# A change to a kernel

A Trainium2 kernel in raw Bass. Each change is traced through the code before it is run; then its result is given, and at the end why.

## The inputs

From the reference program:

~~~python
kernel_name = 'mk_xattn_seq_d1_seqx_r8_48d724'
~~~

The reference program's inputs, by name, type and shape:

~~~text
x: float32 [8, 256, 128]
ctx_768: float32 [8, 1601, 96]
L0_xattn_wq1: float32 [128, 1024]
L0_xattn_wk1: float32 [128, 1024]
L0_xattn_wv1: float32 [128, 1024]
L0_xattn_wo1: float32 [1024, 128]
L0_xattn_bo1: float32 [128]
L0_xattn_g1: float32 [128]
L0_xattn_b1: float32 [128]
L0_xattn_wq2: float32 [128, 1024]
L0_xattn_wk2: float32 [96, 1024]
L0_xattn_wv2: float32 [96, 1024]
L0_xattn_wo2: float32 [1024, 128]
L0_xattn_bo2: float32 [128]
L0_xattn_g2: float32 [128]
L0_xattn_b2: float32 [128]
L0_xattn_w_ff1: float32 [128, 1024]
L0_xattn_b_ff1: float32 [1024]
L0_xattn_w_ff2: float32 [512, 128]
L0_xattn_b_ff2: float32 [128]
L0_xattn_g3: float32 [128]
L0_xattn_b3: float32 [128]
~~~

## The kernel

This version passes the check below. Parts that the changes do not touch are left out, as marked.

~~~python
from contextlib import ExitStack
import concourse.bass as bass
from concourse import mybir
F32 = mybir.dt.float32
F32R = mybir.dt.float32r
ACT = mybir.ActivationFunctionType
ALU = mybir.AluOpType
AX = mybir.AxisListType
P = 128
AUG = 96
EPS = 1e-5
PAIR = 2
NSB = 3
NPS = 4
LEAD_PE = 3
LEAD_ACT = 2
LEAD_DVE = 1
class Shapes:
    def __init__(self, x, ctx, wq, wff1):
        self.B, self.SQ, self.D = x.shape
        _, self.SK, self.DC = ctx.shape
# ... lines 22 to 44 left out
        self.ahead = ahead
        self.nq = nq
        self.mx_groups = mx_groups
# ... lines 48 to 56 left out
class Pair:
    def __init__(self, b, bs, hp, np_):
        self.b, self.bs, self.hp, self.np_ = b, bs, hp, np_
        self.g = b * np_ + hp
    def next(self, n, last_b):
        if self.hp + n < self.np_:
            return Pair(self.b, self.bs, self.hp + n, self.np_)
        if last_b:
            return None
        return Pair(self.b + 1, self.bs + 1, self.hp + n - self.np_, self.np_)
def build(nc, x, ctx, w, out):
    sh = Shapes(x, ctx, w["wq1"], w["w_ff1"])
    B, SQ, D, H, NP_, QT, W, CT, DC = sh.B, sh.SQ, sh.D, sh.H, sh.NP, sh.QT, sh.W, sh.CT, sh.DC
    NSLAB, HC, FC, HD = sh.NSLAB, sh.HC, sh.FC, sh.HD
# ... lines 71 to 75 left out
    SELF = Stage("self", QT, [P] * QT, P, P, 4, 4, 2, 0, [0, 1, 2, 0, 1, 2, 0, 1])
    CROSS = Stage("cross", CT, [P] * (CT - 1) + [sh.CLAST], DC + 1, DC, 2, 4, 16, 4,
                  [t % NSB for t in range(CT)] + [(t + 1) % NSB for t in range(CT)])
    STAGES = (SELF, CROSS)
    with ExitStack() as stack:
# ... lines 81 to 85 left out
        xs = sb("xs", [P, NSLAB, D])
        z = sb("z", [P, 2, 4, D])
# ... lines 88 to 98 left out
        bo = sb("bo", [P, 3, D])
        bff1 = sb("bff1", [P, 2 * FC])
        raw = sb("raw", [P, 3, HD])
        wo = sb("wo", [P, HC, D])
        wt = sb("wt", [P, 3, HC, P])
        a_hi = sb("a_hi", [P, H, P], F32R)
        a_lo = sb("a_lo", [P, H, P], F32R)
        bm = sb("bm", [P, H, D + 2])
# ... lines 107 to 110 left out
        craw = sb("craw", [P, CT, DC])
        ct_hi = sb("ct_hi", [DC + 1, 2, SKP], F32R)
        ct_lo = sb("ct_lo", [DC + 1, 2, SKP], F32R)
        cn_hi = sb("cn_hi", [P, 2, CT, DC + 2], F32R)
        cn_lo = sb("cn_lo", [P, 2, CT, DC + 2], F32R)
# ... lines 116 to 124 left out
        o_sum = sb("o_sum", [P, QT, D])
        o_sb = sb("o_sb", [P, PAIR, QT, D])
        w1_hi = sb("w1_hi", [P, 2 * sh.FF], F32R)
        w1_lo = sb("w1_lo", [P, 2 * sh.FF], F32R)
        w2 = sb("w2", [P, FC, D])
        banks = [stack.enter_context(nc.psum_tensor(f"bank{i}", [P, 512], F32)) for i in range(8)]
        s_ps = banks[0:3]
        u_ps = banks[3]
        mx_ps = banks[4:6]
# ... lines 134 to 140 stand in the diff
            sem(n) for n in ("x_in", "x0_in", "bias_in", "consts", "ctx_in", "stored"))
        w_in = [sem(f"w{c}_in") for c in "qkv"]
        wo_in, ff_in, mt_made, mt_step, bias_added = (
            sem(n) for n in ("wo_in", "ff_in", "mt_made", "mt_step", "bias_added"))
        w_ready, w_hi, w_act, w_dve, bm_set, ones_set = (
            sem(n) for n in ("w_ready", "w_hi", "w_act", "w_dve", "bm_set", "ones_set"))
        wff_ready, wff_hi, wff_lo = sem("wff_ready"), sem("wff_hi"), sem("wff_lo")
        LN = ("var_ready", "rstd_made", "stat_step", "row_step", "z_made", "zt_ready")
        S = {}
        for st in STAGES:
            S[st.name] = {n: sem(f"{st.name}_{n}") for n in (
                "scores_ready", "exp_done", "plo_done", "pv_done", "q_ready", "qhi_done", "qlo_done",
                "mx_ready", "mx_read", "negm_ready", "u_copied", "out_ready", "rden_made",
                "out_read", "half_added", "pair_added", "batch_added", "zhi_done", "zlo_done", "chi_done", "vhi_done",
                "vlo_done") + LN}
        for st in STAGES:
            S[st.name]["mrow_in"] = [sem(f"{st.name}_mrow_in{k}") for k in range(st.nq)]
        FFN = {n: sem(f"ff_{n}") for n in LN}
# ... lines 159 to 161 left out
        def pairs(eng, st, body):
            def batch(b, bs, last):
                for hp in range(NP_):
                    body(Pair(b, bs, hp, NP_), last)
            batch(0, 0, False)
            with eng.Fori(0, (B - 2) // 2) as i:
                for k in range(2):
                    batch(i * 2 + (1 + k), 1 + k, False)
            batch(B - 1, B - 1, True)
        def ahead_pairs(st):
            return [Pair(0, 0, n, NP_) for n in range(st.ahead)]
        def tile_ahead(st, pr, t, n, last):
            nxt = pr.next((t + n) // st.nt, last)
            return (nxt, (t + n) % st.nt) if nxt else None
        def first_tiles(st, n):
            return [(Pair(0, 0, i // st.nt, NP_), i % st.nt) for i in range(n)]
        def needs_prep(st, pr, last):
# ... lines 179 to 184 stand in the diff
            steps = [[] for _ in range(st.nt)]
            nxt = pr.next(st.ahead, last)
            prep = needs_prep(st, pr, last)
            if st is SELF:
                before = pr.next(st.ahead - 1, last)
                if before:
                    steps[0].append(("mx", (before, range(1, 2))))
                if nxt:
                    steps[0].append(("q", None))
                steps[0].append(("scale", 2))
                if nxt:
                    steps[1].append(("mx", (nxt, range(0, 1))))
                if prep:
                    steps[1].append(("z", None))
                steps[1].append(("out", None))
                return steps, nxt
            first = isinstance(pr.g, int) and pr.g == 0
            n0, n1 = (7, CT) if first else (1, 9) if prep else (1, CT)
            if first:
                for k in range(6):
                    steps[k].append(("mx", (pr.next(1, last), share(k, 6))))
            if nxt:
                steps[n0 - 1].append(("q", None))
                for k in range(n0, n1):
                    steps[k].append(("mx", (nxt, share(k - n0, n1 - n0))))
            steps[2].append(("out", None))
            steps[3].append(("scale", 1))
            if prep:
                steps[4].append(("z", None))
                for k in range(4):
                    steps[9 + k].append(("prep", range(k, k + 1)))
            return steps, nxt
        CGROUPS = [range(0, 4), range(4, 8), range(8, 12), range(12, CT)]
# ... lines 218 to 224 stand in the diff
            return sum(by_act(i) for i in range(fill + 1))
        def dve_count(fill):
            return fill + 1 - act_count(fill)
        def width(n):
            return (len(CGROUPS[n]) - 1) * P + (sh.CLAST if n == len(CGROUPS) - 1 else P)
        def heads(t, half, odd, c):
            return t[:, 8 * half + odd:8 * half + odd + 7:2, 0:c]
        def fill_bank(fill):
            return s_ps[fill % NSB]
        def fill_view(fill, c, rows=P):
            return fill_bank(fill)[0:rows, 0:4 * c].rearrange("p (h c) -> p h c", h=4)
        t_ps = [s_ps[2], u_ps, o_ps, m_ps]
        gate_ps = [s_ps[0], mx_ps[0]]
        lin_ps = [s_ps[1], mx_ps[1]]
        ff2_ps = [s_ps[2], u_ps]
        def ffx(c):
            t = wt[:, 0:2].rearrange("p a c d -> p (a c d)") if c % 2 == 0 else raw[:, 1:3].rearrange("p a c -> p (a c)")
# ... lines 242 to 249 left out
        def mrows(sp, st):
            s = S[st.name]
            def row(pr):
                if st is SELF:
                    sp.wait_ge(s["mx_read"], mx_count(st, pr) + st.mx_groups)
# ... lines 255 to 260 left out
            def body(pr, last):
                if st is CROSS and pr.hp == 0 and not last:
# ... lines 263 to 265 left out
                nxt = pr.next(st.ahead, last)
                if nxt:
                    row(nxt)
            for pr in ahead_pairs(st):
# ... lines 270 to 272 left out
        def _(sp):
            for i, n in enumerate(("wq1", "wk1", "wv1")):
                sp.dma_start(raw[:, i, :], w[n]).then_inc(w_in[i], 16)
            sp.dma_start(wo[:], w["wo1"].rearrange("(c p) d -> p c d", p=P)).then_inc(wo_in, 16)
            sp.dma_start(xs[:, QT:], x[1:B].rearrange("b (t p) d -> p (b t) d", p=P)).then_inc(x_in, 16)
            load_context(sp, 0)
            sp.wait_ge(w_ready, 6)
            for i, n in enumerate(("wq2", "wk2", "wv2")):
                sp.dma_start(raw[0:w[n].shape[0], i, :], w[n]).then_inc(w_in[i], 16)
            sp.wait_ge(w_ready, NWG)
            sp.dma_start(wo[:], w["wo2"].rearrange("(c p) d -> p c d", p=P)).then_inc(wo_in, 16)
            mrows(sp, SELF)
            sp.wait_ge(w_ready, NWG + 6)
# ... lines 286 to 306 left out
        def _(pool):
# ... lines 308 to 312 left out
            def add_pairs(st):
# ... lines 314 to 316 left out
                def body(pr, last):
                    if st is CROSS and needs_prep(st, pr, last):
                        if not (isinstance(pr.b, int) and pr.b == 0):
                            pool.wait_ge(s["pv_done"], pr.b * (NP_ * CT))
# ... lines 321 to 323 left out
                    if last and st is SELF and pr.hp == 5:
                        power(S["cross"], 0, 0, QT)
                    if last and st is CROSS and pr.hp == NP_ - 1:
                        for c in range(3):
                            power(FFN, c, c % 2, 4)
                    pool.wait_ge(s["out_read"], pr.g + 1)
                    if pr.hp == 0:
                        if not (isinstance(pr.b, int) and pr.b == 0):
                            pool.wait_ge(s["batch_added"], pr.b)
                        n = STAGES.index(st)
                        before = bo[:, n:n + 1, :].to_broadcast([P, QT, D])
# ... lines 335 to 350 left out
            g.memset(bm[:], 0.0).then_inc(bm_set, 1)
            pool.wait_ge(bm_set, 1)
            g.memset(bm[AUG:AUG + 1, :, D:D + 1], 1.0).then_inc(bm_set, 1)
            g.memset(ct_hi[AUG:AUG + 1].bitcast(F32), 1.0).then_inc(ones_set, 1)
            pool.wait_ge(ones_set, 1)
            g.memset(cn_hi[:, :, :, DC:DC + 2].bitcast(F32), 1.0).then_inc(ones_set, 1)
            g.memset(cn_lo[:, :, :, DC:DC + 2].bitcast(F32), 0.0).then_inc(ones_set, 1)
            pool.wait_ge(consts, 5)
            power(S["self"], 0, 0, QT)
            pool.wait_ge(bias_in, 64)
            add_pairs(SELF)
            pool.wait_ge(S["self"]["pair_added"], B * NP_)
            g.memset(bm[AUG:AUG + 1, :, 0:D], 0.0).then_inc(bm_set, 1)
            pool.wait_ge(bm_set, 3)
            add_pairs(CROSS)
            for c in range(4):
                if c == 0:
                    power(FFN, 3, 1, 4)
                pool.wait_ge(FFN["z_made"], c + 1)
                v = xs[:, 4 * c:4 * c + 4, :]
                g.tensor_tensor(out=v, in0=v, in1=bo[:, 2:3, :].to_broadcast([P, 4, D]),
                                op=ALU.add).then_inc(bias_added, 1)
        @block.scalar
        def _(act):
            def copy(dst, src):
                return nc.scalar.activation(dst, src, ACT.Copy)
            def context_groups(groups, b, kp):
                s = S["cross"]
                for n in groups:
                    fill = b * (16 * NP_ + 4) + n
# ... lines 381 to 389 stand in the diff
                    if i < 6 and by_act(fill):
                        m, k = i // 2, i % 2
                        c = P if m == 0 else rows
                        copy(wt[:, m, 4 * k:4 * k + 4, 0:c], fill_view(fill, c)).then_inc(w_act, 1)
# ... lines 394 to 403 stand in the diff
                        step()
            def scale_out(s, g):
                act.wait_ge(s["rden_made"], g + 1)
                act.wait_ge(s["pair_added"], count(g))
                for hh, bank in enumerate((o_ps, m_ps)):
                    for j in range(QT):
                        i = nc.scalar.activation(o_sb[:, hh, j, :], bank[:, j * (D + 2):j * (D + 2) + D], ACT.Copy,
                                                 scale=rden[:, QT * hh + j:QT * hh + j + 1])
                i.then_inc(s["out_read"], 1)
            def z_parts(st, b, kp):
                s = S[st.name]
                act.wait_ge(s["zt_ready"], b + 1)
                i = copy(zt_hi[:, kp, :], q_bank[st][:, 0:SQ])
                if st is SELF:
                    i = copy(zn_hi[:, kp, :, :], z[:, kp, 0:QT, :])
                i.then_inc(s["zhi_done"], 1)
            def attention(st):
                s = S[st.name]
                def queries(pr):
                    act.wait_ge(s["q_ready"], pr.g + 1)
                    copy(q_hi[0:st.qrows, pr.hp % st.nq, :], q_bank[st][0:st.qrows, :]).then_inc(s["qhi_done"], 1)
                def u_copy(g, k):
                    act.wait_ge(s["pv_done"], (g + 1) * st.nt)
                    act.wait_ge(s["out_ready"], count(g - 1))
                    copy(u_sb[0:st.drows, k, :], u_ps[0:st.drows, :]).then_inc(s["u_copied"], 1)
                def exponentials(pr, t):
# ... lines 430 to 432 left out
                    nc.scalar.activation(p_32[0:kr, k, :], s_ps[bank][0:kr, :], ACT.Exp, scale=SCALE)
                    nc.scalar.activation(p_hi[0:kr, k, :], s_ps[bank][0:kr, :], ACT.Exp,
                                         scale=SCALE).then_inc(s["exp_done"], 1)
                def body(pr, last):
                    steps, nxt = plan(st, pr, last)
                    for t in range(st.nt):
                        if t == 0 and not (isinstance(pr.g, int) and pr.g == 0):
                            u_copy(pr.g - 1, (pr.hp - 1) % 2)
                        ahead = tile_ahead(st, pr, t, LEAD_ACT, last)
                        if ahead:
                            exponentials(*ahead)
                        for what, arg in steps[t]:
                            if what == "z":
                                z_parts(st, pr.b + 1, (pr.bs + 1) % 2)
                            if what == "prep":
                                context_groups(arg, pr.b + 1, (pr.bs + 1) % 2)
                            if what == "q":
# ... lines 450 to 457 stand in the diff
                if st is SELF:
                    scale_out(s, B * NP_ - 2)
                u_copy(B * NP_ - 1, (NP_ - 1) % 2)
            for i in (1, 2, 3):
                act.dma_start(gcol[:, i - 1:i], w[f"g{i}"].rearrange("(p o) -> p o", o=1)).then_inc(gb_in[i - 1], 16)
# ... lines 463 to 465 left out
            for i, n in enumerate(("bo1", "bo2", "b_ff2")):
                act.dma_start(bo[:, i, :], w[n].rearrange("(o d) -> o d", o=1).to_broadcast([P, D])).then_inc(bias_in, 16)
# ... lines 468 to 470 left out
            weights(0, {Z_AFTER: z_first(SELF)})
            attention(SELF)
            weights(1, {LAST_AFTER: [lambda: scale_out(S["self"], B * NP_ - 1)], Z_AFTER: z_first(CROSS)})
            attention(CROSS)
            for k in range(2):
                act.wait_ge(wff_ready, k + 1)
                copy(w1_hi[:, k * 512:(k + 1) * 512], s_ps[k][:]).then_inc(wff_hi, 1)
            def high(c):
                act.wait_ge(FFN["zt_ready"], c + 1)
                copy(q_hi[:, c, :], t_ps[c][:]).then_inc(ffz_hi, 1)
            high(0)
            scale_out(S["cross"], B * NP_ - 1)
# ... lines 483 to 493 left out
        def _(dve):
            v = nc.vector
            def context_groups(groups, b, kp):
                s = S["cross"]
                for n in groups:
                    dve.wait_ge(s["chi_done"], b * 4 + n + 1)
                    cols = slice(CGROUPS[n][0] * P, CGROUPS[n][0] * P + width(n))
                    i = v.tensor_tensor(out=ct_lo[0:DC, kp, cols], in0=mx_ps[n % 2][0:DC, 0:width(n)],
                                        in1=ct_hi[0:DC, kp, cols].bitcast(F32), op=ALU.subtract)
# ... lines 503 to 511 stand in the diff
                            m, k = i // 2, i % 2
# ... lines 513 to 528 stand in the diff
                        step()
            def make_mt(parts):
                dve.wait_ge(consts, 3)
                for k, i in parts:
                    dve.wait_ge(gb_in[i], 32)
                    v.tensor_scalar(mt[:, k, :], fold[:], gcol[:, i:i + 1], None, ALU.mult).then_inc(mt_step, 1)
                for k, i in parts:
                    dve.wait_ge(mt_step, k + 1)
                    col = mt[:, k, AUG:AUG + 1]
                    if k == 1:
                        ins = v.memset(col, 0.0)
                    else:
                        ins = v.tensor_copy(col, bcol[:, i:i + 1])
                    ins.then_inc(mt_made, 1)
            def row_tiles(b):
                return [xs[:, bass.ds(b * QT + i, 1), :].rearrange("p o d -> p (o d)") for i in range(QT)]
            def ln_stats(s, tiles, c, k):
                n = len(tiles)
                for i in range(n):
                    v.bn_stats(stats[:, k, i, :], tiles[i]).then_inc(s["stat_step"], 1)
                dve.wait_ge(s["stat_step"], c * (2 * n) + n)
                v.tensor_copy(veps[:, k, 0:1], stats[:, k, 0, 0:1])
                for i in range(n):
                    v.bn_aggr(mv[:, k, i, :], stats[:, k, i, :]).then_inc(s["stat_step"], 1)
                dve.wait_ge(s["stat_step"], c * (2 * n) + 2 * n)
                v.tensor_scalar(veps[:, k, 0:n], mv[:, k, 0:n, 1], EPS, None, ALU.add).then_inc(s["var_ready"], 1)
# ... lines 555 to 562 left out
            def z_parts(st, b, kp):
                s = S[st.name]
# ... lines 565 to 567 left out
                if st is SELF:
# ... lines 569 to 571 left out
            def denominators(st, g):
                s = S[st.name]
                dve.wait_ge(s["out_ready"], g + 1)
                for hh, bank in enumerate((o_ps, m_ps)):
                    den = bank[:, 0:QT * (D + 2)].rearrange("p (j c) -> p j c", j=QT)[:, :, D:D + 1]
                    i = v.reciprocal(rden[:, QT * hh:QT * hh + QT].rearrange("p (j o) -> p j o", o=1), den)
                i.then_inc(s["rden_made"], 1)
            def add_batch(st, b):
                s = S[st.name]
                dve.wait_ge(s["pair_added"], (b + 1) * NP_)
                rows = xs[:, bass.ds(b * QT, QT), :]
                v.tensor_tensor(out=rows, in0=o_sum[:], in1=rows, op=ALU.add).then_inc(s["batch_added"], 1)
            def next_norm(st, hp, t):
                if st is SELF and (hp, t) == (6, 1):
                    ln_stats(S["cross"], row_tiles(0), 0, 0)
                if st is CROSS and hp == NP_ - 1:
                    if t == 4:
                        ln_stats(FFN, chunk_tiles(0), 0, 0)
                    if t == 5:
                        ln_stats(FFN, chunk_tiles(1), 1, 1)
                    if t == 6:
                        ln_rows(FFN, chunk_tiles(0), 0, 0)
                    if t == 7:
                        ln_rows(FFN, chunk_tiles(1), 1, 1)
                    if t == 8:
                        ln_stats(FFN, chunk_tiles(2), 2, 0)
            def attention(st):
                s = S[st.name]
                def queries(pr):
                    k = pr.hp % st.nq
                    dve.wait_ge(s["qhi_done"], pr.g + 1)
                    v.tensor_tensor(out=q_lo[0:st.qrows, k, :], in0=q_bank[st][0:st.qrows, :],
                                    in1=q_hi[0:st.qrows, k, :].bitcast(F32), op=ALU.subtract).then_inc(s["qlo_done"], 1)
                def maxima(pr, groups, mx=mx_banks[st]):
                    k = pr.hp % st.nq
                    for n in groups:
                        dve.wait_ge(s["mx_ready"], mx_count(st, pr) + n + 1)
                        if n == 0:
                            dve.wait_ge(s["mrow_in"][k], count(pr.g // st.nq * 64))
                        if st is SELF:
                            src = mx[n % len(mx)][:].rearrange("p (j k) -> p j k", j=QT)
                            v.tensor_reduce(negm[:, k, QT * n:QT * n + QT], src, AX.X, ALU.max,
                                            negate=True).then_inc(s["mx_read"], 1)
                        else:
                            v.tensor_reduce(mxp[:, k, n // 4, n % 4:n % 4 + 1], mx[n % len(mx)][:, 0:MXW[n % 4]],
                                            AX.X, ALU.max).then_inc(s["mx_read"], 1)
                    if st is CROSS and n == st.mx_groups - 1:
                        dve.wait_ge(s["mx_read"], mx_count(st, pr) + n + 1)
                        v.tensor_reduce(negm[:, k, :], mxp[:, k], AX.X, ALU.max, negate=True).then_inc(s["negm_ready"], 1)
# ... lines 621 to 625 left out
                def body(pr, last):
                    steps, nxt = plan(st, pr, last)
                    for t in range(st.nt):
                        ahead = tile_ahead(st, pr, t, LEAD_DVE, last)
                        if ahead:
                            low_part(*ahead)
                        for what, arg in steps[t]:
                            if what == "z":
                                z_parts(st, pr.b + 1, (pr.bs + 1) % 2)
                            if what == "prep":
                                context_groups(arg, pr.b + 1, (pr.bs + 1) % 2)
                            if what == "q":
                                queries(nxt)
                            if what == "mx":
                                maxima(*arg)
                            if what == "out" and not (isinstance(pr.g, int) and pr.g == 0):
                                denominators(st, pr.g - 1)
                        if t == 0 and pr.hp == 2 and not (isinstance(pr.b, int) and pr.b == 0):
                            add_batch(st, pr.b - 1)
                        if t == 1 and pr.hp == 1 and not last:
                            ln_stats(s, row_tiles(pr.b + 1), pr.b + 1, (pr.bs + 1) % 2)
                        if t == 1 and pr.hp == 2 and not last:
# ... lines 648 to 666 stand in the diff
            def chunk_tiles(c):
                return [xs[:, 4 * c + i, :] for i in range(4)]
            def feed_forward():
                for k in range(2):
                    dve.wait_ge(wff_hi, k + 1)
                    cols = slice(k * 512, (k + 1) * 512)
                    v.tensor_tensor(out=w1_lo[:, cols], in0=s_ps[k][:], in1=w1_hi[:, cols].bitcast(F32),
                                    op=ALU.subtract).then_inc(wff_lo, 1)
# ... lines 675 to 689 stand in the diff
                gated(3)
                ff_add(2)
                ff_add(3)
            def low(c):
                dve.wait_ge(ffz_hi, c + 1)
# ... lines 695 to 702 left out
                                           scalar=bff1[:, f:f + 1], in1=p_32[:, f % 2, :],
                                           op0=ALU.add, op1=ALU.mult).then_inc(act_done, 1)
            def ff_add(c):
                dve.wait_ge(ff2_ready, c + 1)
                dve.wait_ge(bias_added, c + 1)
# ... lines 708 to 716 stand in the diff
            dve.wait_ge(x_in, 16)
            attention(SELF)
            ln_rows(S["cross"], row_tiles(0), 0, 0)
            weights(1, {LAST_AFTER: [lambda: denominators(SELF, B * NP_ - 1)],
                        SUM_AFTER: [lambda: add_batch(SELF, B - 1)],
                        Z_AFTER: [lambda: z_parts(CROSS, 0, 0)]})
            dve.wait_ge(S["self"]["batch_added"], B)
            attention(CROSS)
            feed_forward()
        @block.tensor
        def _(pe):
            mm = nc.tensor.matmul
            def three(dst, k_hi, k_lo, m_hi, m_lo, first=True, last=True):
                mm(dst, k_hi, m_hi, start=first, stop=False)
                mm(dst, k_hi, m_lo, start=False, stop=False)
                return mm(dst, k_lo, m_hi, start=False, stop=last)
            def context_groups(groups, b, kp):
                s = S["cross"]
                for n in groups:
                    if n == 0:
                        pe.wait_ge(ctx_in, (b + 1) * 32)
                    fill = b * (16 * NP_ + 4) + n
                    pe.wait_ge(s["mx_read"], count(fill - 1))
                    for t in CGROUPS[n]:
# ... lines 741 to 758 stand in the diff
                    for step in after.get(i, ()):
                        step()
                for m in range(3):
                    pe.wait_ge(w_in[m], 16 * (n + 1))
                    r, c = (P, P) if m == 0 else (rows, rows)
                    by = (mt[:, (0, 1, 0)[m], :] if n == 0 else mt[:, 2, :] if m == 0 else ident[0:DC, 0:DC])
                    for k in range(2):
                        fill = NWG * n + 2 * m + k
                        bank_free(fill)
                        for i in range(4):
                            ins = mm(fill_view(fill, c)[:, i, :], raw[0:r, m, (4 * k + i) * P:(4 * k + i + 1) * P], by,
# ... lines 770 to 794 stand in the diff
                pe.wait_ge(s["qlo_done"], n_queries)
                if st is CROSS:
                    pe.wait_ge(s["out_read"], n_out)
                for j in range(QT):
                    ins = nc.tensor.transpose(q_bank[st][:, j * P:(j + 1) * P], z[:, kp, j, :], ident[:])
                ins.then_inc(s["zt_ready"], 1)
            def outputs(st, g, hp, n_queries):
                s = S[st.name]
                pe.wait_ge(s["u_copied"], g + 1)
                pe.wait_ge(s["out_read"], count(g))
                if st is CROSS:
                    pe.wait_ge(s["qlo_done"], n_queries)
                for hh, bank in enumerate((o_ps, m_ps)):
                    h = hp * PAIR + hh
                    for j in range(QT):
                        c = hh * SQ + j * P
# ... lines 811 to 816 stand in the diff
                    if st is SELF:
                        c = slice(t * P, (t + 1) * P)
                        return zt_hi[:, kp, c], zt_lo[:, kp, c]
                    c = slice(t * P, t * P + st.krows[t])
                    return ct_hi[:, kp, c], ct_lo[0:DC, kp, c]
                def queries(pr):
                    kp = pr.bs % 2
                    if pr.hp < st.ahead:
                        pe.wait_ge(s["zlo_done"], pr.b + 1)
                    pe.wait_ge(s["qlo_done"], count(pr.g))
                    if st is CROSS:
                        pe.wait_ge(s["out_read"], count(pr.g - st.ahead - 1))
                    for hh in range(PAIR):
                        dst = q_bank[st][0:st.qrows, hh * SQ:(hh + 1) * SQ]
                        h = pr.hp * PAIR + hh
                        ah, al = a_hi[:, h, 0:st.qrows], a_lo[:, h, 0:st.qrows]
                        zh, zl = zt_hi[:, kp, :], zt_lo[:, kp, :]
                        ins = three(dst, ah, al, zh, zl)
                    ins.then_inc(s["q_ready"], 1)
                def maxima(pr, groups, mx=mx_banks[st]):
                    kp, k = pr.bs % 2, pr.hp % st.nq
                    for n in groups:
                        if n == 0:
                            pe.wait_ge(s["qhi_done"], pr.g + 1)
                            if st is CROSS:
                                pe.wait_ge(s["mx_read"], mx_count(st, Pair(pr.b, 0, 0, NP_)))
                        pe.wait_ge(s["mx_read"], count(mx_count(st, pr) + n + 1 - len(mx)))
                        if st is SELF:
                            for j in range(QT):
                                c = (QT * n + j) * P
                                ins = mm(mx[n % len(mx)][:, j * SQ:(j + 1) * SQ], q_hi[:, k, c:c + P], zt_hi[:, kp, :],
                                         start=True, stop=True)
                        else:
                            c, x0, xw = n // 4 * P, MX0[n % 4], MXW[n % 4]
                            ins = mm(mx[n % len(mx)][:, 0:xw], q_hi[0:DC, k, c:c + P], ct_hi[0:DC, kp, x0:x0 + xw],
                                     start=True, stop=True)
                        ins.then_inc(s["mx_ready"], 1)
                def scores(pr, t):
# ... lines 855 to 859 left out
                    if d <= NSB:
                        pe.wait_ge(s["exp_done"], count(pr.g * st.nt + t - d + 1))
                    dst = s_ps[st.bank(pr.hp, t)][0:kr, :]
                    kh, kl = key_parts(kp, t)
                    r = st.drows
                    mm(dst, kh, q_hi[0:r, k, :], start=True, stop=False)
                    mm(dst, kh[0:st.qrows], q_lo[0:st.qrows, k, :], start=False, stop=False)
                    mm(dst, kl, q_hi[0:st.qrows, k, :], start=False, stop=True).then_inc(s["scores_ready"], 1)
                def values(pr, t):
                    kp, k, kr = pr.bs % 2, st.slot(pr.hp, t), st.krows[t]
                    if t == 0:
                        pe.wait_ge(s["u_copied"], count(pr.g))
                        if st is CROSS and pr.hp == 0:
                            pe.wait_ge(s["vlo_done"], 2 * pr.b + 2)
                    pe.wait_ge(s["plo_done"], pr.g * st.nt + t + 1)
                    if st is SELF:
                        vh, vl = zn_hi[:, kp, t, :], zn_lo[:, kp, t, :]
                    else:
                        vh, vl = cn_hi[0:kr, kp, t, 0:DC + 1], cn_lo[0:kr, kp, t, 0:DC + 1]
                    three(u_ps[0:st.drows, :], vh, vl, p_hi[0:kr, k, :], p_lo[0:kr, k, :],
                          t == 0, t == st.nt - 1).then_inc(s["pv_done"], 1)
                def body(pr, last):
                    steps, nxt = plan(st, pr, last)
                    for t in range(st.nt):
                        ahead = tile_ahead(st, pr, t, LEAD_PE, last)
                        if ahead:
                            scores(*ahead)
                        after = []
                        for what, arg in steps[t]:
                            if what == "z":
                                z_transposed(st, pr.b + 1, (pr.bs + 1) % 2, nxt.g + 1, pr.g)
                            if what == "prep":
                                context_groups(arg, pr.b + 1, (pr.bs + 1) % 2)
                            if what == "q":
                                queries(nxt)
                            if what == "mx":
                                maxima(*arg)
                            if what == "out" and not (isinstance(pr.g, int) and pr.g == 0):
                                args = (pr.g - 1, (pr.hp - 1) % NP_, nxt.g + 1 if nxt else B * NP_)
                                if st is SELF:
                                    after = [args]
                                else:
                                    outputs(st, *args)
# ... lines 903 to 921 stand in the diff
            def feed_forward():
                pe.wait_ge(ff_in, 32)
                pe.wait_ge(S["cross"]["exp_done"], B * NP_ * CT)
                for k in range(2):
                    mm(s_ps[k][:], mt[:, 3, :], raw[:, 0, k * 512:(k + 1) * 512],
                       start=True, stop=True).then_inc(wff_ready, 1)
                transposed(0)
                outputs(CROSS, B * NP_ - 1, NP_ - 1, B * NP_)
# ... lines 930 to 941 left out
            def transposed(c):
                pe.wait_ge(FFN["z_made"], c + 1)
                if c >= 2:
                    pe.wait_ge(S["cross"]["out_read"], B * NP_)
                for i in range(4):
                    ins = nc.tensor.transpose(t_ps[c][:, i * P:(i + 1) * P], z[:, c % 2, i, :], ident[:])
                ins.then_inc(FFN["zt_ready"], 1)
# ... lines 949 to 955 left out
            def second(c):
                pe.wait_ge(act_done, FC * (c + 1))
                pe.wait_ge(ff_added, count(c - 1))
                for j in range(4):
                    for f in range(FC):
# ... lines 961 to 977 stand in the diff
          "w_ff1", "b_ff1", "w_ff2", "b_ff2", "g3", "b3")
def kernel(**inputs):
    import numpy as np
    import concourse.bacc as bacc
# ... lines 982 to 992 left out
~~~

## The check

Each version is built for the chip and then run in the instruction-level simulator with its race detector on. The run must end, and the outputs must be finite and agree with the reference within bounds. A version can fail by a data race, a semaphore race, a deadlock, NaN or inf, wrong values, a read of memory that it has not written, or a refusal by the build. The simulator fills memory that was never written with NaN and refuses most reads of bytes that still belong to an earlier tile.

## Change 1, to the kernel above

~~~diff
--- before.py
+++ after.py
@@ -134,7 +134,7 @@
         o_ps = banks[6]
         m_ps = banks[7]
         mx_banks = {SELF: mx_ps[0:1], CROSS: mx_ps}
-        FIRST_MX = {SELF: (mx_ps[0], m_ps), CROSS: (mx_ps[0], mx_ps[1], o_ps, s_ps[2])}
+        FIRST_MX = {SELF: (mx_ps[0], m_ps), CROSS: (mx_ps[0], mx_ps[1], o_ps, u_ps)}
         q_bank = {SELF: mx_ps[1], CROSS: m_ps}
         gb_in = [sem(f"gb{i}_in") for i in (1, 2, 3)]
         x_in, x0_in, bias_in, consts, ctx_in, stored = (
@@ -179,6 +179,16 @@
             return not last and pr.hp + st.ahead + 1 == NP_
         def mx_count(st, pr):
             return pr.g * st.mx_groups + (pr.b + 1) * st.mx_per_batch
+        def start(st):
+            p = [Pair(0, 0, n, NP_) for n in range(4)]
+            if st is SELF:
+                return [("q", p[0]), ("b", 0), ("q", p[1]), ("mx", (p[0], range(2))), ("b", 1), ("q", p[2]),
+                        ("mx", (p[1], range(2))), ("b", 2), ("q", p[3]), ("mx", (p[2], range(2))), ("b", 3),
+                        ("mx", (p[3], range(1)))]
+            steps = [("q", p[0])]
+            for k in range(4):
+                steps += [("b", k), ("mx", (p[0], share(k, 4)))]
+            return steps + [("q", p[1])]
         def share(k, n):
             return range(16 * k // n, 16 * (k + 1) // n)
         def plan(st, pr, last):
@@ -218,7 +228,7 @@
         NWG = 14
         ACT_FILLS = (1, 3, 5, 11, 13)
         CTX_AFTER = {1: 0, 3: 1, 5: 2, 7: 3}
-        LAST_AFTER, SUM_AFTER, Z_AFTER = 1, 6, 9
+        LAST_AFTER, SUM_AFTER, Z_AFTER = 1, 5, 7
         def by_act(fill):
             return fill % NWG in ACT_FILLS
         def act_count(fill):
@@ -381,9 +391,15 @@
                     act.wait_ge(s["mx_ready"], fill + 1)
                     cols = slice(CGROUPS[n][0] * P, CGROUPS[n][0] * P + width(n))
                     copy(ct_hi[0:DC, kp, cols], mx_ps[n % 2][0:DC, 0:width(n)]).then_inc(s["chi_done"], 1)
+            def b_product(n, k):
+                fill, rows = NWG * n + 10 + k, P if n == 0 else DC
+                if by_act(fill):
+                    act.wait_ge(w_ready, fill + 1)
+                    act.wait_ge(bm_set, 2 + n)
+                    copy(heads(bm, k % 2, k // 2, D)[0:rows], fill_view(fill, D, rows)).then_inc(w_act, 1)
             def weights(n, after):
                 rows = P if n == 0 else DC
-                for i in range(NWG):
+                for i in range(NWG - 4):
                     fill = NWG * n + i
                     if by_act(fill) or 6 <= i < 10:
                         act.wait_ge(w_ready, fill + 1)
@@ -394,10 +410,6 @@
                     if 6 <= i < 10:
                         odd, half = (i - 6) // 2, (i - 6) % 2
                         copy(heads(a_hi, half, odd, rows), fill_view(fill, rows)).then_inc(w_hi, 1)
-                    if i >= 10 and by_act(fill):
-                        act.wait_ge(bm_set, 2 + n)
-                        odd, half = (i - 10) // 2, (i - 10) % 2
-                        copy(heads(bm, half, odd, D)[0:rows], fill_view(fill, D, rows)).then_inc(w_act, 1)
                     if n and i in CTX_AFTER:
                         context_groups([CTX_AFTER[i]], 0, 0)
                     for step in after.get(i, ()):
@@ -450,8 +462,11 @@
                                 queries(nxt)
                             if what == "scale" and not (isinstance(pr.g, int) and pr.g < arg):
                                 scale_out(s, pr.g - arg)
-                for pr in ahead_pairs(st):
-                    queries(pr)
+                for what, arg in start(st):
+                    if what == "q":
+                        queries(arg)
+                    if what == "b":
+                        b_product(STAGES.index(st), arg)
                 for pr, t in first_tiles(st, LEAD_ACT):
                     exponentials(pr, t)
                 pairs(act, st, body)
@@ -503,9 +518,15 @@
                     if n == len(CGROUPS) - 1:
                         i = v.tensor_copy(ct_hi[0:DC, kp, sh.SK:sh.SK + 1], mx_ps[n % 2][0:DC, width(n) - 1:width(n)])
                     i.then_inc(s["mx_read"], 1)
+            def b_product(n, k):
+                fill, rows = NWG * n + 10 + k, P if n == 0 else DC
+                if not by_act(fill):
+                    dve.wait_ge(bm_set, 2 + n)
+                    dve.wait_ge(w_ready, fill + 1)
+                    v.tensor_copy(heads(bm, k % 2, k // 2, D)[0:rows], fill_view(fill, D, rows)).then_inc(w_dve, 1)
             def weights(n, after):
                 rows = P if n == 0 else DC
-                for i in range(NWG):
+                for i in range(NWG - 4):
                     fill = NWG * n + i
                     if not by_act(fill):
                         if i < 6:
@@ -513,16 +534,11 @@
                             c = P if m == 0 else rows
                             dve.wait_ge(w_ready, fill + 1)
                             v.tensor_copy(wt[:, m, 4 * k:4 * k + 4, 0:c], fill_view(fill, c)).then_inc(w_dve, 1)
-                        elif i < 10:
+                        else:
                             odd, half = (i - 6) // 2, (i - 6) % 2
                             dve.wait_ge(w_hi, 4 * n + i - 6 + 1)
                             v.tensor_tensor(out=heads(a_lo, half, odd, rows), in0=fill_view(fill, rows),
                                             in1=heads(a_hi, half, odd, rows).bitcast(F32), op=ALU.subtract).then_inc(w_dve, 1)
-                        else:
-                            odd, half = (i - 10) // 2, (i - 10) % 2
-                            dve.wait_ge(bm_set, 2 + n)
-                            dve.wait_ge(w_ready, fill + 1)
-                            v.tensor_copy(heads(bm, half, odd, D)[0:rows], fill_view(fill, D, rows)).then_inc(w_dve, 1)
                     if n and i in CTX_AFTER:
                         context_groups([CTX_AFTER[i]], 0, 0)
                     for step in after.get(i, ()):
@@ -648,19 +664,13 @@
                             ln_rows(s, row_tiles(pr.b + 1), pr.b + 1, (pr.bs + 1) % 2)
                         if last:
                             next_norm(st, pr.hp, t)
-                if st is SELF:
-                    queries(Pair(0, 0, 0, NP_))
-                    for pr in ahead_pairs(st):
-                        nxt = pr.hp + 1
-                        if nxt < st.ahead:
-                            queries(Pair(0, 0, nxt, NP_))
-                            maxima(pr, range(2), FIRST_MX[st])
-                        else:
-                            maxima(pr, range(1), FIRST_MX[st])
-                else:
-                    queries(Pair(0, 0, 0, NP_))
-                    maxima(Pair(0, 0, 0, NP_), range(st.mx_groups), FIRST_MX[st])
-                    queries(Pair(0, 0, 1, NP_))
+                for what, arg in start(st):
+                    if what == "q":
+                        queries(arg)
+                    if what == "b":
+                        b_product(STAGES.index(st), arg)
+                    if what == "mx":
+                        maxima(*arg, FIRST_MX[st])
                 for pr, t in first_tiles(st, LEAD_DVE):
                     low_part(pr, t)
                 pairs(dve, st, body)
@@ -675,15 +685,15 @@
                 low(0)
                 denominators(CROSS, B * NP_ - 1)
                 low(1)
-                add_batch(CROSS, B - 1)
-                dve.wait_ge(S["cross"]["batch_added"], B)
-                ln_stats(FFN, chunk_tiles(3), 3, 1)
                 gated(0)
                 ln_rows(FFN, chunk_tiles(2), 2, 0)
                 gated(1)
                 low(2)
+                add_batch(CROSS, B - 1)
+                dve.wait_ge(S["cross"]["batch_added"], B)
+                ln_stats(FFN, chunk_tiles(3), 3, 1)
+                ff_add(0)
                 ln_rows(FFN, chunk_tiles(3), 3, 1)
-                ff_add(0)
                 gated(2)
                 low(3)
                 ff_add(1)
@@ -708,9 +718,9 @@
                 r = xs[:, 4 * c:4 * c + 4, :]
                 v.tensor_tensor(out=r, in0=ff2_ps[c % 2][:].rearrange("p (j d) -> p j d", j=4), in1=r,
                                 op=ALU.add).then_inc(ff_added, 1)
+            make_mt(((0, 0), (1, 0)))
             dve.wait_ge(x0_in, 16)
             ln_stats(S["self"], row_tiles(0), 0, 0)
-            make_mt(((0, 0), (1, 0)))
             ln_rows(S["self"], row_tiles(0), 0, 0)
             weights(0, {Z_AFTER: [lambda: z_parts(SELF, 0, 0)]})
             make_mt(((2, 1), (3, 2)))
@@ -741,18 +751,18 @@
                         kr, o = CROSS.krows[t], (t - CGROUPS[n][0]) * P
                         ins = nc.tensor.transpose(mx_ps[n % 2][0:DC, o:o + kr], craw[0:kr, t, :], ident[0:kr, 0:kr])
                     ins.then_inc(s["mx_ready"], 1)
+            def bank_free(fill):
+                if fill >= NSB:
+                    if by_act(fill - NSB):
+                        pe.wait_ge(w_act, act_count(fill - NSB))
+                    else:
+                        pe.wait_ge(w_dve, dve_count(fill - NSB))
             def weights(n, after):
                 rows = P if n == 0 else DC
                 pe.wait_ge(mt_made, 2 if n == 0 else 4)
                 pe.wait_ge(consts, 3)
                 if n:
                     pe.wait_ge(S["self"]["exp_done"], B * NP_ * QT)
-                def bank_free(fill):
-                    if fill >= NSB:
-                        if by_act(fill - NSB):
-                            pe.wait_ge(w_act, act_count(fill - NSB))
-                        else:
-                            pe.wait_ge(w_dve, dve_count(fill - NSB))
                 def others(i):
                     if n and i in CTX_AFTER:
                         context_groups([CTX_AFTER[i]], 0, 0)
@@ -770,25 +780,31 @@
                                      start=True, stop=True)
                         ins.then_inc(w_ready, 1)
                         others(2 * m + k)
-                pe.wait_ge(wo_in, 16 * (n + 1))
-                for what in ("a", "b"):
-                    for k in range(4):
-                        odd, half = k // 2, k % 2
-                        fill = NWG * n + (6 if what == "a" else 10) + k
-                        bank_free(fill)
-                        pe.wait_ge(w_act, act_count(NWG * n + 5))
-                        pe.wait_ge(w_dve, dve_count(NWG * n + 5))
-                        r = slice(64 * odd, 64 * odd + 64)
-                        for i in range(4):
-                            c = 4 * half + i
-                            if what == "a":
-                                ins = mm(fill_view(fill, rows)[:, i, :], wt[r, 0, c, :], wt[r, 1, c, 0:rows],
-                                         start=True, stop=True)
-                            else:
-                                ins = mm(fill_view(fill, D, rows)[:, i, :], wt[r, 2, c, 0:rows], wo[r, c, :],
-                                         start=True, stop=True)
-                        ins.then_inc(w_ready, 1)
-                        others((6 if what == "a" else 10) + k)
+                for k in range(4):
+                    fill = NWG * n + 6 + k
+                    bank_free(fill)
+                    pe.wait_ge(w_act, act_count(NWG * n + 5))
+                    pe.wait_ge(w_dve, dve_count(NWG * n + 5))
+                    odd, half = k // 2, k % 2
+                    r = slice(64 * odd, 64 * odd + 64)
+                    for i in range(4):
+                        c = 4 * half + i
+                        ins = mm(fill_view(fill, rows)[:, i, :], wt[r, 0, c, :], wt[r, 1, c, 0:rows],
+                                 start=True, stop=True)
+                    ins.then_inc(w_ready, 1)
+                    others(6 + k)
+            def b_product(n, k):
+                fill, rows = NWG * n + 10 + k, P if n == 0 else DC
+                if k == 0:
+                    pe.wait_ge(wo_in, 16 * (n + 1))
+                bank_free(fill)
+                odd, half = k // 2, k % 2
+                r = slice(64 * odd, 64 * odd + 64)
+                for i in range(4):
+                    c = 4 * half + i
+                    ins = mm(fill_view(fill, D, rows)[:, i, :], wt[r, 2, c, 0:rows], wo[r, c, :],
+                             start=True, stop=True)
+                ins.then_inc(w_ready, 1)
             def z_transposed(st, b, kp, n_queries, n_out):
                 s = S[st.name]
                 pe.wait_ge(s["z_made"], b + 1)
@@ -811,6 +827,9 @@
                         ins = mm(bank[:, j * (D + 2):(j + 1) * (D + 2)], u_sb[0:st.drows, hp % 2, c:c + P], bm[0:st.drows, h, :],
                                  start=True, stop=True)
                 ins.then_inc(s["out_ready"], 1)
+            def weights_copied(n):
+                pe.wait_ge(w_act, act_count(NWG * (n + 1) - 1))
+                pe.wait_ge(w_dve, dve_count(NWG * (n + 1) - 1))
             def attention(st):
                 s = S[st.name]
                 def key_parts(kp, t):
@@ -903,19 +922,15 @@
                         values(pr, t)
                         for g, hp, n_queries in after:
                             outputs(st, g, hp, n_queries)
-                if st is SELF:
-                    queries(Pair(0, 0, 0, NP_))
-                    for pr in ahead_pairs(st):
-                        nxt = pr.hp + 1
-                        if nxt < st.ahead:
-                            queries(Pair(0, 0, nxt, NP_))
-                            maxima(pr, range(2), FIRST_MX[st])
-                        else:
-                            maxima(pr, range(1), FIRST_MX[st])
-                else:
-                    queries(Pair(0, 0, 0, NP_))
-                    maxima(Pair(0, 0, 0, NP_), range(st.mx_groups), FIRST_MX[st])
-                    queries(Pair(0, 0, 1, NP_))
+                pe.wait_ge(w_dve, dve_count(NWG * STAGES.index(st) + 9))
+                for what, arg in start(st):
+                    if what == "q":
+                        queries(arg)
+                    if what == "b":
+                        b_product(STAGES.index(st), arg)
+                    if what == "mx":
+                        maxima(*arg, FIRST_MX[st])
+                weights_copied(STAGES.index(st))
                 for pr, t in first_tiles(st, LEAD_PE):
                     scores(pr, t)
                 pairs(pe, st, body)
@@ -961,17 +976,12 @@
                         ins = mm(ff2_ps[c % 2][:, j * D:(j + 1) * D], ffx(c)[:, f * 512 + j * P:f * 512 + (j + 1) * P],
                                  w2[:, f, :], start=f == 0, stop=f == FC - 1)
                 ins.then_inc(ff2_ready, 1)
-            def weights_copied(n):
-                pe.wait_ge(w_act, act_count(NWG * (n + 1) - 1))
-                pe.wait_ge(w_dve, dve_count(NWG * (n + 1) - 1))
             weights(0, {Z_AFTER: [lambda: z_transposed(SELF, 0, 0, 0, 0)]})
-            weights_copied(0)
             attention(SELF)
             def z_first():
                 pe.wait_ge(S["self"]["out_read"], B * NP_)
                 z_transposed(CROSS, 0, 0, 0, 0)
             weights(1, {LAST_AFTER: [lambda: outputs(SELF, B * NP_ - 1, NP_ - 1, B * NP_)], Z_AFTER: [z_first]})
-            weights_copied(1)
             attention(CROSS)
             feed_forward()
 _NAMES = ("wq1", "wk1", "wv1", "wo1", "bo1", "g1", "b1", "wq2", "wk2", "wv2", "wo2", "bo2", "g2", "b2",
~~~

### Trace

1. The diff, in order.
- `FIRST_MX[CROSS]` takes `u_ps` (bank 3) for `s_ps[2]`.
- `start(st)` is new: one list of q, b and mx steps for all engines.
- `LAST_AFTER, SUM_AFTER, Z_AFTER` go from 1, 6, 9 to 1, 5, 7.
- ACT, DVE and PE: fills 10..13 leave `weights` and become `b_product`, touching `bm`, `wt`, `wo`, `s_ps`, `w_ready`, `w_act`, `w_dve`.
- DVE tail: `add_batch(CROSS, B-1)` and `ln_stats(FFN, .., 3, 1)` move after `low(2)`. `ff_add(0)` moves before `ln_rows(.., 3, 1)`.
- `make_mt(((0, 0), (1, 0)))` moves before `x0_in`.
- PE: `bank_free` is hoisted. `weights_copied` goes inside `attention`, after `start`. A wait on `w_dve` for fill 9 precedes `start`.

2. Fill numbering. Stage 0 has b fills 10, 11, 12, 13 in `s_ps` banks 1, 2, 0, 1. `by_act` gives DVE, ACT, DVE, ACT. Stage 1 has fills 24..27 in banks 0, 1, 2, 0, with the same owners. Does `bank_free` still match? Fill 10 waits for fill 7, with `dve_count(7)` = 8 - 3 = 5; DVE fills through 7 are 0, 2, 4, 6, 7, which is five. Fill 13 waits for fill 10 at `w_dve` 8, and DVE's b0 is the eighth increment. The last one, fill 27, waits for fill 24 (DVE). The counts agree, and each semaphore keeps one incrementing engine.

3. The b products lost the waits for fill `NWG*n+5`. Who guards `wt[r, 2, ...]`? The first a product executes `pe.wait_ge(w_act, act_count(NWG * n + 5))` and the DVE twin earlier on the same queue, covering fills 4 and 5. `wo_in` is still awaited at k == 0. This closes.

4. PE queries now start before `weights_copied`. Are `a_hi` and `a_lo` complete? PE waits `w_dve` at `dve_count(9)` = 10 - 3 = 7, and DVE's fills 0, 2, 4, 6, 7, 8, 9 are seven. The `a_hi` writes by ACT are covered because DVE waits `w_hi` up to 4 before the last `a_lo` subtraction. `zlo_done` covers zt. Closed through that transitive chain.

5. SELF interleave. PE runs q0, b0, q1, mx p0, b1, q2, mx p1, b2, q3, mx p2, b3, mx p3 group 0. DVE follows the same order, and ACT takes the q and b entries. Can they block each other?
- q1 on PE needs `qlo_done` 1, from DVE q0, which needs ACT q0.
- DVE b0 needs `w_ready` 11, which PE issues before q1.
- ACT b1 needs `w_ready` 12, after mx p0. PE's mx p0 needs only `qhi_done` 1 and a nonpositive `mx_read` count.
- Middle: q3 needs `qlo_done` 3, from DVE q2, ahead of it.
- Last: ACT b3 follows q3 and needs `w_ready` 14. PE reaches b3 after mx p2, which needs DVE reads that precede DVE's own b3 entry.

The q and mx subsequence equals the removed one, with p3 still taking `range(1)` and its other group in the body's `range(1, 2)`. No cycle.

6. SP waits `w_ready` NWG before loading `wo2` and before `mrows(sp, SELF)`. Does anything before b3 need an mrow? DVE's wait is `count(pr.g // st.nq * 64)`, which is 0 for g 0..3. PE maxima have no mrow wait. So b3 is reached without SP, and `wo` is overwritten only after `w_ready` 14, when its readers have completed.

7. CROSS interleave: q0, then four times b k and groups 4k..4k+3, then q1. `share(k, 4)` gives 0..3 up to 12..15. PE waits `mx_read` 4 at n == 0, then n = 4 waits 4+4+1-4 = 5, and n = 15 waits 16. The `negm` reduction fires only when n == 15, in the fourth call. DVE b0 waits `bm_set` 3. Pool gives it after `pair_added` B*NP_, which needs the last SELF `scale_out` on ACT at i = 1, earlier on its queue. Pool's memset touches `bm[AUG]` and the DVE and ACT copies cover rows 0:DC after it, so these are ordered too.

8. `u_ps` as the fourth maxima bank. Before the first write, `outputs(SELF, B*NP_-1, ...)` waits `u_copied` B*NP_, so ACT's last read is done. After the last use, `values(p0, 0)` writes it. Is DVE's read of group 15 finished? Body 0 at t = 0 issues the p1 maxima for `share(0, 6)` = 0, 1 before `values`. With two banks, n = 1 waits `mx_read` 4+16+1+1-2 = 20, all sixteen p0 reads. That wait closes the bank conflict the Trainium skill's PSUM page warns of. Meanwhile fills 24..27 stay in `s_ps`, disjoint from banks 4, 5, 6, 3.

9. `outputs` reads `bm`, and `scores` overwrites `s_ps`. Both follow `weights_copied`, which waits `w_act` at `act_count(13)` = 5 and `w_dve` 9 in stage 0. ACT and DVE reach those copies before their exponentials and low parts, so there is no block.

10. Step points. Indices 1, 5, 7 all lie below 10, so no `after` entry is dropped. At 7 in stage 1, PE's `z_first` waits the SELF `out_read`, given by ACT at i = 1. `m_ps` is then free, and context group 3 uses `mx_ps[1]`. DVE `add_batch` at 5 waits Pool, which depends only on the step at 1. In stage 0, z goes to `mx_ps[1]`, with z made before `weights(0)`. The early `make_mt` needs `consts` and `gb_in` only, and its step numbers are unchanged.

11. Feed-forward tail. Pool's first act after CROSS is `power(FFN, 3, 1, 4)`, which needs DVE's `ln_stats` of chunk 3, and only then can `bias_added` reach 1. DVE now does that ln_stats before `ff_add(0)`, so this pair does not cycle. `gated(0)`, `gated(1)` and `low(2)` have no printed need for `bias_added`. Data: chunk 3 statistics still follow `batch_added` B, and `ff_add(0)` writes `xs[0:4]`, disjoint from `xs[12:16]`.

12. Could `ff_add(0)` before `ln_rows(3)` deadlock? It needs `ff2_ready` 1, from PE `second(0)`. If PE issued `transposed(3)` (which waits `z_made` 4) before `second(0)`, it would. That PE order is in left-out lines 930 to 941. The printed DVE order has `low(3)` after `gated(2)`, compatible with `second(0)` first but not deciding it. No printed line shows the cycle.

13. Weighing: weight counts, banks, first-use data and interleaving all close. The riskiest new access is `u_ps` in the first CROSS maxima, closed by the `mx_read` 20 wait before `values`. The residual risk is a deadlock from the tail order of step 12. The forecast is a pass.

Verdict before the run: it passes the check (chance of passing: 80 in 100).

### Result

The version passed the check.

## Why change 1 passed

A near version failed with a data race:

~~~text
RaceCondition: Single-core race (core 0)
READ(a_hi) without proper synchronization with prior op WRITE(a_hi) which is Activation instruction #19, but this READ is only synchronized with Activation instructions through #18.
Prior Instruction I-1177 : ACT Activation wait:S[w_ready]>=9 out=[dt.float32r@a_hi_set+128:[[2048, 128], [256, 4], [1, 128]]] in=[dt.float32@bank2_set:[[512, 128], [1, 512]], 0, 1, 0] func=ActivationFunctionType.Copy  update:S[w_hi]++1
[cut]
~~~

From that version to this one:

~~~diff
--- before.py
+++ after.py
@@ -923,4 +923,5 @@
                         for g, hp, n_queries in after:
                             outputs(st, g, hp, n_queries)
+                pe.wait_ge(w_dve, dve_count(NWG * STAGES.index(st) + 9))
                 for what, arg in start(st):
                     if what == "q":
~~~

The place most easily broken is the first query of a stage. `start(st)` begins with q on pair 0. PE then reads `a_hi[:, h, ...]` for heads 0 and 1, and b0 to b3, with `weights_copied`, come later.

`Z_AFTER` fell from 9 to 7, so DVE's `z_parts` now runs after fill 7. `zlo_done` therefore implies only the first two a products. Head 1 is written by ACT in fill 8 (odd 1, half 0).

The near version lacked just `pe.wait_ge(w_dve, dve_count(NWG * STAGES.index(st) + 9))`. Its message names that fill: the write waits `w_ready>=9`, goes to `a_hi_set+128` and reads bank 2, which is 8 % 3. It is Activation instruction #19, and the read was ordered only through #18. That the reader is PE's q0 is likely; the message does not name it.

In this version `dve_count(9)` is 10 - 3 = 7. DVE's seventh increment is the `a_lo` subtraction of fill 9, issued after its `w_hi` 4 wait, so all four `a_hi` copies are complete. In stage 1 the count is 24 - 8 = 16, the same point.

The rule comes from the message and the code: a read on another engine needs a wait chain that covers its own producer, and an earlier fill's semaphore does not supply one. The pass settles nothing about the chip.

The trace in hindsight. The forecast was right. Step 4 decided it: it asked whether `a_hi` and `a_lo` are complete and closed this with `w_dve` 7 and the `w_hi` 4 chain, the very wait the near version lacked. It did not say that the move of `Z_AFTER` to 7 makes `zlo_done` too weak, and step 13 ranked `u_ps` as the riskiest access instead.



Steps 11 and 12 rest partly on left-out lines: the body of `power` and PE's feed-forward order. The pass settles their doubt, since the new tail order does not deadlock in the simulator.

To carry over. When a block whose semaphore waits ordered several buffers is moved later, or a ready signal is issued earlier, check for each first read that a remaining wait reaches the last producer of what it reads, here fill 8 and not fill 7.
